# A change to a kernel

A Trainium2 kernel in raw Bass. Each change is traced through the code before it is run; then its result is given, and at the end why.

## The inputs

The reference program's inputs, by name, type and shape:

~~~text
r_ds_input: float32 [2048, 13]
r_sp_input: int32 [2048, 26]
L0_rec_emb_tables: float32 [26, 12500, 32]
L0_rec_lin_tables: float32 [26, 12500, 1]
L0_rec_lin_w: float32 [1, 13]
L0_rec_lin_b: float32 [1]
L0_rec_w1: float32 [256, 45]
L0_rec_b1: float32 [256]
L0_rec_w2: float32 [128, 256]
L0_rec_b2: float32 [128]
L0_rec_fw: float32 [1, 128]
L0_rec_fb: float32 [1]
~~~

## The kernel

This version passes the check below. Lines that stand in the diff are not repeated here, as marked.

~~~python
import concourse.bass as bass
from concourse import mybir
from contextlib import ExitStack
def build_deep_fm(nc, dense_rows, sparse, cols, table, tabs, w1x, w2t, b2c, fwc, wlx, out):
    fp32 = mybir.dt.float32
    bf16 = mybir.dt.bfloat16
    fp16 = mybir.dt.float16
    f32r = mybir.dt.float32r
    i32 = mybir.dt.int32
    ALU = mybir.AluOpType
# ... lines 11 to 17 stand in the diff
    W = table.shape[1]
    E = W - 1
    H1 = w1x.shape[1]
# ... lines 21 to 27 stand in the diff
    assert tabs.shape[2] == TW
# ... lines 29 to 67 stand in the diff
    ctx = ExitStack()
    with ctx:
        def sb(name, shape, dt=fp32):
            return ctx.enter_context(nc.sbuf_tensor(name, shape, dt))
        def pb(name, shape, dt=fp32):
            return ctx.enter_context(nc.psum_tensor(name, shape, dt))
        def sem(name):
            return ctx.enter_context(nc.semaphore(name))
        field_base = sb("field_base", [P, F], i32)
# ... lines 77 to 86 stand in the diff
        col_chunk = sb("col_chunk", [R, P], i32)
        col_code = sb("col_code", [R, 2, P], fp16)
        codes = [sb(f"codes{k}", [P, 2, N], fp16) for k in range(3)]
        distance = sb("distance", [P, ACT_GATES, N], bf16)
        gates = sb("gates", [P, SLOTS, N], f32r)
        key_i = sb("key_i", [P, 2, CHUNKS], i32)
        key_of = sb("key_of", [P, CHUNKS])
        minus_key = sb("minus_key", [P, CHUNKS])
        one = sb("one", [P, 1])
        part_i = sb("part_i", [P, 1], i32)
        sub_i = sb("sub_i", [P, 1], i32)
        sub_id = sb("sub_id", [P, 1])
        stage = sb("stage", [P, TW])
        high = [sb(f"high{k}", [P, CHUNKS, PARTS, M], f32r) for k in range(2)]
        low = [sb(f"low{k}", [P, CHUNKS, PARTS, M], f32r) for k in range(2)]
# ... lines 102 to 108 stand in the diff
        w2_sb = sb("w2_sb", [P, HC, H2])
# ... lines 110 to 129 stand in the diff
        made_ident = sem("made_ident")
        consts_made = sem("consts_made")
        fold_step = sem("fold_step")
        idx_step = sem("idx_step")
        idx_set = sem("idx_set")
# ... lines 135 to 140 stand in the diff
        act_gates = sem("act_gates")
        gates_used = sem("gates_used")
        picked = sem("picked")
        summed = sem("summed")
        picked_squared = sem("picked_squared")
        sq_summed = sem("sq_summed")
        gathered = [sem(f"gathered{k}") for k in range(RING)]
        gathered_end = sem("gathered_end")
        squared = sem("squared")
        reduced = sem("reduced")
        folded = sem("folded")
        sums_squared = sem("sums_squared")
        lin_copied = sem("lin_copied")
        x_made = sem("x_made")
        h1_done = sem("h1_done")
        h1_made = sem("h1_made")
        h2_done = sem("h2_done")
        h2_made = sem("h2_made")
        y_done = sem("y_done")
        y_made = sem("y_made")
        stored = sem("stored")
        block = ctx.enter_context(nc.Block())
        @block.sync
# ... lines 164 to 180 stand in the diff
                src = codes_dram[:, f * TILES + b * TB:f * TILES + (b + 1) * TB, :].rearrange("q t p -> q (t p)")
                sp.dma_start(codes[j % 3][:, :, :], src.unsqueeze(0).broadcast_to([P, 2, N])
                             ).then_inc(codes_in[j % 3], 16)
# ... lines 184 to 201 stand in the diff
            pool.iota(field_base[:, :], pattern=[[CATS, F]], base=0, channel_multiplier=0).then_inc(made_ids, 1)
            pool.iota(part_i[:, :], pattern=[[0, 1]], base=0, channel_multiplier=1).then_inc(made_ids, 1)
            pool.iota(key_i[:, 0, :], pattern=[[P, CHUNKS]], base=0, channel_multiplier=1).then_inc(made_ids, 1)
            pool.iota(key_i[:, 1, :], pattern=[[-P, CHUNKS]], base=0, channel_multiplier=-1).then_inc(made_ids, 1)
            pool.memset(ident[:, :], 0.0).then_inc(made_ident, 1)
            pool.wait_ge(made_ident, 1)
            pool.affine_select(out=ident[:, :], in_=ident[:, :], compare_op=ALU.not_equal, fill=1.0,
                               base=0, pattern=[[-1, P]], channel_multiplier=1).then_inc(made_ident, 1)
            for t in range(TILES):
                if t < 2:
                    pool.wait_ge(idx_set, t + 1)
# ... lines 213 to 220 stand in the diff
                    ).then_inc(gathered_end if t == LAST and g >= SPLIT else gathered[t % RING], 16)
        @block.vector
        def _(dve):
            def table_rows(step, t0, t1):
                c = slice(t0 * F, t1 * F)
                nc.vector.tensor_scalar(idx_wrap[:, c], idx_raw[:, c], 0, CATS, ALU.is_lt,
                                        ALU.mult).then_inc(idx_step, 1)
                dve.wait_ge(idx_step, step + 1)
                nc.vector.scalar_tensor_tensor(idx_wrap[:, c], idx_raw[:, c], CATS - 1, idx_wrap[:, c], ALU.min,
                                               ALU.add).then_inc(idx_step, 1)
                dve.wait_ge(idx_step, step + 2)
                nc.vector.scalar_tensor_tensor(
# ... lines 233 to 251 stand in the diff
                into = acc[:, b, :, :] if f == 0 else cand[j % 2][0:M, :, :]
                dve.wait_ge(gates_used, (j + 1) * CHUNKS)
                nc.vector.scalar_tensor_tensor(
                    into, codes[j % 3][0:M, SUB, :].unsqueeze(1).broadcast_to([M, PARTS, N]), sub_id[0:M, 0:1],
                    cand[j % 2][0:M, :, :], ALU.is_equal, ALU.mult).then_inc(picked, 1)
                if f > 0:
                    dve.wait_ge(picked, j + 1)
                    nc.vector.tensor_tensor(acc[:, b, :, :], acc[:, b, :, :], cand[j % 2][0:M, :, :],
                                            ALU.add).then_inc(summed, 1)
            def add_squares(j):
                f, b = JOBS[j]
                dve.wait_ge(picked_squared, j + 1)
                if f > 0:
# ... lines 265 to 289 stand in the diff
            nc.vector.scalar_tensor_tensor(col_wrap[:, :], col_raw[:, :], CATS - 1, col_wrap[:, :], ALU.min,
                                           ALU.add).then_inc(col_step, 1)
            dve.wait_ge(col_step, 2)
            nc.vector.tensor_scalar(col_raw[:, :], col_wrap[:, :], 0, None, ALU.max).then_inc(col_step, 1)
            dve.wait_ge(col_step, 3)
            nc.vector.tensor_scalar(col_hi[:, :], col_raw[:, :], 7, None, ALU.arith_shift_right).then_inc(col_step, 1)
            nc.vector.tensor_scalar(col_wrap[:, :], col_raw[:, :], P - 1, None, ALU.bitwise_and).then_inc(col_step, 1)
            dve.wait_ge(col_step, 5)
            nc.vector.tensor_scalar(col_raw[:, :], col_hi[:, :], 373, None, ALU.mult).then_inc(col_step, 1)
            dve.wait_ge(col_step, 6)
            nc.vector.tensor_scalar(col_chunk[:, :], col_raw[:, :], 12, None, ALU.arith_shift_right).then_inc(col_step, 1)
            dve.wait_ge(col_step, 7)
            nc.vector.scalar_tensor_tensor(col_code[:, KEY, :], col_chunk[:, :], P, col_wrap[:, :], ALU.mult,
# ... lines 303 to 377 stand in the diff
                    act.wait_ge(picked, j + 1)
                    nc.scalar.activation(sq_acc[:, b, :, :], acc[:, b, :, :], ACT.Square).then_inc(picked_squared, 1)
                else:
                    act.wait_ge(summed, j + 1 - BLOCKS)
                    nc.scalar.activation(cand[j % 2][0:M, :, :], cand[j % 2][0:M, :, :], ACT.Square).then_inc(picked_squared, 1)
            def square_rows(t, at, f0, f1):
                if at >= 1:
                    act.wait_ge(reduced, 2 * at)
                nc.scalar.activation(
                    squares[:, f0 * E:f1 * E].rearrange("p (f e) -> p f e", e=E),
                    rows[t % RING][:, f0 * W:f1 * W].rearrange("p (f w) -> p f w", w=W)[:, :, 0:E],
                    ACT.Square).then_inc(squared, 1)
# ... lines 390 to 398 stand in the diff
                nc.scalar.activation(h1[:, c, w], (H1A, H1B)[c][m][:, w], ACT.Relu).then_inc(h1_made, 1)
            def relu2(m):
                w = COLS[m]
                act.wait_ge(h2_done, m + 1)
# ... lines 403 to 479 stand in the diff
                f, b = JOBS[j]
                g = j * CHUNKS + k
                if k < DVE_GATES:
# ... lines 483 to 522 stand in the diff
            def layer2(m):
                w = COLS[m]
                pe.wait_ge(h1_made, m * HC + HC)
                for k in range(HC):
                    last = nc.tensor.matmul(H2P[m][:, w], w2_sb[:, k, :], h1[:, k, w], start=(k == 0), stop=(k == HC - 1))
                last.then_inc(h2_done, 1)
            def layer3(m):
                w = COLS[m]
                c = slice(BLOCK[m] * N + w.start, BLOCK[m] * N + w.stop)
# ... lines 532 to 537 stand in the diff
                elif j >= BLOCKS + 2:
                    pe.wait_ge(sq_summed, j - 1 - BLOCKS)
                for k in range(CHUNKS):
                    chunk(j, k)
                    if (j, k) in STEPS:
# ... lines 543 to 553 stand in the diff
                            layer3(m)
                        else:
# ... lines 556 to 579 stand in the diff
    import concourse.bacc as bacc
    from concourse.bass_utils import run_bass_kernel_spmd
    ds, sp, emb, lin, lin_w, lin_b, w1, b1, w2, b2, fw, fb = (np.asarray(a) for a in (
        r_ds_input, r_sp_input, L0_rec_emb_tables, L0_rec_lin_tables, L0_rec_lin_w, L0_rec_lin_b,
        L0_rec_w1, L0_rec_b1, L0_rec_w2, L0_rec_b2, L0_rec_fw, L0_rec_fb))
    B = sp.shape[0]
    F, C, E = emb.shape
    H1, H2 = w1.shape[0], w2.shape[0]
    P, M = 128, 7
    J, PARTS, CHUNKS = 11, 3, 9
    zero = np.zeros((1, H1), w1.dtype)
    one = np.ones((1, 1), w1.dtype)
    both = np.concatenate([emb, lin], axis=2)
    def by_lo(a):
        m, c, w = a.shape
        a = np.concatenate([a, np.zeros((m, CHUNKS * J * P - c, w), a.dtype)], axis=1)
        a = a.reshape(m, CHUNKS, J, P, PARTS, w // PARTS).transpose(0, 3, 1, 4, 2, 5)
        a = a.reshape(m, P, CHUNKS, PARTS, J * (w // PARTS))
        a = np.concatenate([a, np.zeros((m, P, CHUNKS, PARTS, 1), a.dtype)], axis=4)
        return np.ascontiguousarray(a).reshape(m, P, CHUNKS * PARTS * (J * (w // PARTS) + 1))
    arrays = {
        "dense_rows": np.concatenate([np.ascontiguousarray(ds.T), np.ones((2, B), ds.dtype)], axis=0),
        "sparse": np.ascontiguousarray(sp.reshape(B // P, P, F).transpose(1, 0, 2)).reshape(P, (B // P) * F),
# ... lines 603 to 613 stand in the diff
           for n, a in arrays.items()]
    out = nc.dram_tensor("out", (ds.shape[0], 1), mybir.dt.float32, kind="ExternalOutput").ap()
    build_deep_fm(nc, *aps, out)
    return run_bass_kernel_spmd(nc, [arrays], core_ids=[0]).results[0]["out"]
~~~

## The check

Each version is built for the chip and then run in the instruction-level simulator with its race detector on. The run must end, and the outputs must be finite and agree with the reference within bounds. A version can fail by a data race, a semaphore race, a deadlock, NaN or inf, wrong values, a read of memory that it has not written, or a refusal by the build. The simulator fills memory that was never written with NaN and refuses most reads of bytes that still belong to an earlier tile. The race detector takes semaphore waits and drains, with what follows from them, as order. Queue order serves between TensorE's matmuls and transposes, except in the row-tile case below; on another engine it does not order a compute instruction's write after an earlier compute instruction's read, whatever the distance. It also counts as data races, when nothing orders them, two engines on one PSUM bank and 32-partition quadrant, reads included; two matmuls from different row tiles of one tiling mode into one bank and quadrant; and two Pool instructions in which different Q7 cores both read or both write the same 16 partitions, the cores being counted from each operand's start partition. A wait on an engine's compute instruction covers its earlier compute instructions. Most reads of SBUF or PSUM bytes last written under another tensor's name are refused, padding included.

## Change 1, to the kernel above

~~~diff
--- before.py
+++ after.py
@@ -11,7 +11,7 @@
     ACT = mybir.ActivationFunctionType
     AX = mybir.AxisListType
     P = 128
-    X, B = dense_rows.shape[0] + 33, dense_rows.shape[1]
+    X, B = w1x.shape[0], dense_rows.shape[1]
     TILES = B // P
     F = sparse.shape[1] // TILES
     CATS = table.shape[0] // F
@@ -21,7 +21,6 @@
     H2 = w2t.shape[1]
     HC = H1 // P
     MMF = tabs.shape[0]
-    GF = F - MMF
     J, PARTS, CW, CHUNKS = 11, 3, 11, 9
     M = J * CW + 1
     TW = CHUNKS * PARTS * M
@@ -29,39 +28,42 @@
     TB = 4
     N = TB * P
     BLOCKS = TILES // TB
+    PEF = [MMF - 1, MMF - 1, MMF, MMF]
+    GF = [F - PEF[t // TB] for t in range(TILES)]
+    GMAX = max(GF)
+    SQ, SUM, BOTH = slice(0, E), slice(E, 2 * E), slice(E, E + W)
+    LIN = slice(2 * E, 2 * E + 1)
+    V = E + W
     RING = 3
     SLOTS = 18
     R = MMF * TILES
-    DVE_GATES = 5
+    DVE_GATES = 4
     ACT_GATES = CHUNKS - DVE_GATES
     FIRST_ACT = 2
     PIECES = 3
     PC = CHUNKS // PIECES
+    CS = PARTS * M
+    def casts_until(f, k):
+        return k + 1 if f == 0 else CHUNKS + (f - 1) * PIECES + k // PC + 1
     KEY, SUB = range(2)
-    JOBS = [(f, b) for f in range(MMF - 2) for b in range(BLOCKS)]
-    FULL = len(JOBS)
-    JOBS += [(MMF - 2, 0), (MMF - 2, 1), (MMF - 1, 0), (MMF - 1, 1),
-             (MMF - 2, 2), (MMF - 1, 2), (MMF - 2, 3), (MMF - 1, 3)]
+    JOBS = [(f, b) for f in range(MMF) for b in range(BLOCKS) if f < PEF[b]]
     NJ = len(JOBS)
-    LAST_OF = [JOBS.index((MMF - 1, b)) for b in range(BLOCKS)]
-    CASTS = {}
-    for f in range(1, MMF - 1):
-        for g in range(PIECES):
-            CASTS[(f - 1) * BLOCKS + g] = [(f, g)]
-    CASTS[FULL] = [(MMF - 1, 0), (MMF - 1, 1)]
-    CASTS[FULL + 1] = [(MMF - 1, 2)]
-    TILE_AT = {}
-    for t in range(12):
-        TILE_AT[2 * t + 2] = t
-    TILE_AT[25], TILE_AT[26], TILE_AT[27] = 12, 13, 14
+    FIRST_OF = [min(j for j, (g, b) in enumerate(JOBS) if g == f) for f in range(MMF)]
+    LAST_OF = [JOBS.index((PEF[b] - 1, b)) for b in range(BLOCKS)]
+    CASTS = {FIRST_OF[f - 1] + g: (f, g) for f in range(1, MMF) for g in range(PIECES)}
+    TILE_AT = {2 * t + 2: t for t in range(11)}
+    TILE_AT[23], TILE_AT[24], TILE_AT[25] = 11, 12, 13
     LAST = TILES - 1
-    SPLIT = GF - 4
+    SPLIT = GF[LAST] - 3
+    def gathered_until(t):
+        return 16 * sum(GF[u] for u in range(t % RING, t + 1, RING))
     F1, F2, L1A, L1B, L2, L3 = range(6)
-    J0 = FULL + 4
-    STEPS = {(J0, 0): (0, F1), (J0, 4): (0, F2), (J0, 7): (0, L1A), (J0 + 1, 0): (0, L1B), (J0 + 1, 2): (0, L2),
-             (J0 + 1, 4): (0, L3), (J0 + 1, 6): (1, F1), (J0 + 2, 0): (1, F2), (J0 + 2, 2): (1, L1A),
-             (J0 + 2, 4): (1, L1B), (J0 + 2, 6): (1, L2), (J0 + 2, 8): (1, L3), (J0 + 3, 0): (2, F1),
-             (J0 + 3, 2): (2, F2), (J0 + 3, 4): (2, L1A), (J0 + 3, 6): (2, L1B), (J0 + 3, 8): (2, L2)}
+    A0, A1 = LAST_OF[0] + 2, LAST_OF[0] + 3
+    STEPS = {(A0, 0): (0, F1), (A0, 2): (0, F2), (A0, 5): (0, L1A), (A0, 7): (0, L1B),
+             (A1, 0): (0, L2), (A1, 2): (0, L3), (A1, 4): (1, F1), (A1, 6): (1, F2),
+             (A1 + 1, 0): (1, L1A), (A1 + 1, 2): (1, L1B), (A1 + 1, 4): (1, L2), (A1 + 1, 6): (1, L3),
+             (NJ - 1, 6): (2, F1), (NJ - 1, 8): (2, F2)}
+    assert A1 + 1 == NJ - 2
     COLS = [slice(0, N)] * 3 + [slice(0, N - P), slice(N - P, N)]
     BLOCK = [0, 1, 2, 3, 3]
     codes_dram = nc.dram_tensor("codes_dram", (2, R, P), fp16).ap()
@@ -77,10 +79,9 @@
         idx_raw = sb("idx_raw", [P, TILES * F], i32)
         idx_wrap = sb("idx_wrap", [P, TILES * F], i32)
         row_idx = sb("row_idx", [P, TILES * F], i32)
-        rows = [sb(f"rows{k}", [P, GF * W]) for k in range(RING)]
-        squares = sb("squares", [P, GF * E])
-        g_sum = sb("g_sum", [P, TILES + 1, W])
-        g_sq = sb("g_sq", [P, TILES + 1, E])
+        rows = [sb(f"rows{k}", [P, GMAX * W]) for k in range(RING)]
+        squares = sb("squares", [P, GMAX * E])
+        sums = sb("sums", [P, TILES + 1, V])
         col_raw = sb("col_raw", [R, P], i32)
         col_wrap = sb("col_wrap", [R, P], i32)
         col_hi = sb("col_hi", [R, P], i32)
@@ -102,7 +103,9 @@
         acc = sb("acc", [M, BLOCKS, PARTS, N])
         sq_acc = sb("sq_acc", [M, BLOCKS, PARTS, N])
         ident = sb("ident", [P, P])
-        fold = sb("fold", [P, PARTS, W])
+        ident16 = sb("ident16", [P, P], fp16)
+        fold = sb("fold", [P, PARTS, V])
+        fold_sq = sb("fold_sq", [P, PARTS, E + 1])
         fold_part = sb("fold_part", [P, CW])
         xT = sb("xT", [X, B])
         w1_sb = sb("w1_sb", [X, H1])
@@ -110,20 +113,23 @@
         b2_sb = sb("b2_sb", [H2, 1])
         fw_sb = sb("fw_sb", [H2, 1])
         wl_sb = sb("wl_sb", [X, 1])
-        h1 = stage[:, 0:HC * N].rearrange("p (c n) -> p c n", n=N)
-        h2 = stage[:, HC * N:(HC + 1) * N]
-        sum_sq = stage[0:E, (HC + 1) * N:(HC + 2) * N]
-        y = stage[0:1, (HC + 2) * N:(HC + 2) * N + B] if TW >= (HC + 2) * N + B else sb("y", [1, B])
+        h1 = sb("h1", [P, HC, N])
+        h2 = sb("h2", [P, N])
+        sum_sq = sb("sum_sq", [2 * E, N])
+        y = sb("y", [1, 2, N])
         cand = [pb(f"cand{k}", [P, PARTS, N]) for k in range(2)]
         bank_a = pb("bank_a", [P, N])
         bank_b = pb("bank_b", [P, N])
-        SUM_BANK = [bank_b] * 3 + [bank_a] * 2
-        H1A, H1B, H2P, YP = ([bank_b] * 3 + [cand[k][:, q, :]] * 2 for k, q in ((0, 0), (0, 1), (0, 2), (1, 0)))
+        TOTAL = [bank_b, bank_b, bank_b, bank_a, cand[0][:, 1, :]]
+        H1A = [bank_b, bank_b, cand[0][:, 0, :], cand[1][:, 0, :], cand[1][:, 0, :]]
+        H1B = [bank_b, bank_b, cand[0][:, 1, :], cand[1][:, 1, :], cand[1][:, 1, :]]
+        H2P = [bank_b, bank_b, cand[0][:, 2, :], cand[1][:, 2, :], cand[1][:, 2, :]]
+        YP = [bank_b, bank_b, bank_b, cand[0][:, 0, :], cand[0][:, 2, :]]
         idx_in = sem("idx_in")
         cols_in = sem("cols_in")
         weights_in = sem("weights_in")
         stage_in = sem("stage_in")
-        first_in = [sem(f"first_in{g}") for g in range(PIECES)]
+        first_in = [sem(f"first_in{c}") for c in range(CHUNKS)]
         codes_out = sem("codes_out")
         codes_in = [sem(f"codes_in{k}") for k in range(3)]
         made_ids = sem("made_ids")
@@ -135,6 +141,7 @@
         col_step = sem("col_step")
         high_made = sem("high_made")
         low_made = sem("low_made")
+        key_spread = sem("key_spread")
         key_copied = sem("key_copied")
         distance_made = sem("distance_made")
         dve_gates = sem("dve_gates")
@@ -164,17 +171,16 @@
         def _(sp):
             sp.dma_start(idx_raw[:, :], sparse).then_inc(idx_in, 16)
             sp.dma_start(col_raw[:, :], cols).then_inc(cols_in, 16)
-            S = TW // PIECES
-            for g in range(PIECES):
-                sp.dma_start(stage[:, g * S:(g + 1) * S], tabs[0, :, g * S:(g + 1) * S]).then_inc(first_in[g], 16)
-            sp.dma_start(xT[W:X, :], dense_rows).then_inc(weights_in, 16)
+            for c in range(CHUNKS):
+                sp.dma_start(stage[:, c * CS:(c + 1) * CS], tabs[0, :, c * CS:(c + 1) * CS]).then_inc(first_in[c], 16)
+            sp.wait_ge(col_step, 9)
+            sp.dma_start(codes_dram.rearrange("q r p -> r q p"), col_code[:, :, :]).then_inc(codes_out, 16)
+            sp.dma_start(xT[V:X, :], dense_rows).then_inc(weights_in, 16)
             sp.dma_start(w1_sb[:, :], w1x).then_inc(weights_in, 16)
             sp.dma_start(w2_sb[:, :, :], w2t.rearrange("(c p) n -> p c n", p=P)).then_inc(weights_in, 16)
             sp.dma_start(b2_sb[:, :], b2c).then_inc(weights_in, 16)
             sp.dma_start(fw_sb[:, :], fwc).then_inc(weights_in, 16)
             sp.dma_start(wl_sb[:, :], wlx).then_inc(weights_in, 16)
-            sp.wait_ge(col_step, 9)
-            sp.dma_start(codes_dram.rearrange("q r p -> r q p"), col_code[:, :, :]).then_inc(codes_out, 16)
             sp.wait_ge(codes_out, 16)
             def load_codes(j):
                 f, b = JOBS[j]
@@ -184,18 +190,15 @@
             for j in range(3):
                 load_codes(j)
             for f in range(1, MMF):
-                sp.wait_ge(low_made, f * PIECES)
+                sp.wait_ge(low_made, casts_until(f - 1, CHUNKS - 1))
                 sp.dma_start(stage[:, :], tabs[f, :, :]).then_inc(stage_in, 16)
-                for j in range((f - 1) * BLOCKS + 3, min(f * BLOCKS + 3, NJ)):
+                for j in range(FIRST_OF[f - 1] + 3, min(FIRST_OF[f] + 3, NJ)):
                     sp.wait_ge(picked, j - 2)
                     load_codes(j)
-            for j in range((MMF - 1) * BLOCKS + 3, NJ):
-                sp.wait_ge(picked, j - 2)
-                load_codes(j)
             for m in range(BLOCKS + 1):
                 sp.wait_ge(y_made, m + 1)
                 c = slice(BLOCK[m] * N + COLS[m].start, BLOCK[m] * N + COLS[m].stop)
-                sp.dma_start(out[c, :].rearrange("n o -> o n"), y[:, c]).then_inc(stored, 16)
+                sp.dma_start(out[c, :].rearrange("n o -> o n"), y[:, m % 2, COLS[m]]).then_inc(stored, 16)
             sp.wait_ge(stored, 16 * (BLOCKS + 1))
         @block.gpsimd
         def _(pool):
@@ -213,8 +216,8 @@
                 if t >= RING:
                     pool.wait_ge(reduced, 2 * (t - RING + 1))
                 pool.nop(nofuse=True)
-                for g in range(GF):
-                    at = t * F + MMF + g
+                for g in range(GF[t]):
+                    at = t * F + F - GF[t] + g
                     pool.indirect_dma_start(
                         out=rows[t % RING][:, g * W:(g + 1) * W], out_offset=None, in_=table[:, :],
                         in_offset=bass.IndirectOffsetOnAxis(ap=row_idx[:, at:at + 1], axis=0),
@@ -233,19 +236,21 @@
                     row_idx[:, c].rearrange("p (t f) -> p t f", f=F), idx_wrap[:, c].rearrange("p (t f) -> p t f", f=F),
                     0, field_base[:, :].unsqueeze(1).broadcast_to([P, t1 - t0, F]), ALU.max, ALU.add).then_inc(idx_set, 1)
             def make_gates(j, k0, k1):
-                dve.wait_ge(key_copied, j + 1)
+                if j == 0:
+                    dve.wait_ge(key_spread, 1)
+                else:
+                    dve.wait_ge(key_copied, j)
                 for k in range(k0, k1):
                     g = j * CHUNKS + k
                     if g >= SLOTS:
                         dve.wait_ge(gates_used, g - SLOTS + 1)
                     nc.vector.tensor_scalar(gates[:, g % SLOTS, :], bank_a[:, :], key_of[:, k:k + 1], None,
                                             ALU.is_equal).then_inc(dve_gates, 1)
-            def low_piece(f, g):
-                dve.wait_ge(high_made, f * PIECES + g + 1)
-                c = slice(g * PC, (g + 1) * PC)
-                s = slice(g * PC * PARTS * M, (g + 1) * PC * PARTS * M)
-                nc.vector.tensor_tensor(low[f % 2][:, c, :, :].rearrange("p c q m -> p (c q m)"), stage[:, s],
-                                        high[f % 2][:, c, :, :].rearrange("p c q m -> p (c q m)"),
+            def low_piece(f, c0, c1):
+                dve.wait_ge(high_made, casts_until(f, c1 - 1))
+                nc.vector.tensor_tensor(low[f % 2][:, c0:c1, :, :].rearrange("p c q m -> p (c q m)"),
+                                        stage[:, c0 * CS:c1 * CS],
+                                        high[f % 2][:, c0:c1, :, :].rearrange("p c q m -> p (c q m)"),
                                         ALU.subtract).then_inc(low_made, 1)
             def pick(j):
                 f, b = JOBS[j]
@@ -265,25 +270,21 @@
                     nc.vector.tensor_tensor(sq_acc[:, b, :, :], sq_acc[:, b, :, :], cand[j % 2][0:M, :, :],
                                             ALU.add).then_inc(sq_summed, 1)
             def sum_rows(t, at, f0, f1):
-                nc.vector.tensor_reduce(g_sum[:, at, :], rows[t % RING][:, f0 * W:f1 * W]
+                nc.vector.tensor_reduce(sums[:, at, BOTH], rows[t % RING][:, f0 * W:f1 * W]
                                         .rearrange("p (f w) -> p w f", w=W), AX.X, ALU.add).then_inc(reduced, 1)
                 dve.wait_ge(squared, at + 1)
-                nc.vector.tensor_reduce(g_sq[:, at, :], squares[:, f0 * E:f1 * E]
+                nc.vector.tensor_reduce(sums[:, at, SQ], squares[:, f0 * E:f1 * E]
                                         .rearrange("p (f e) -> p e f", e=E), AX.X, ALU.add).then_inc(reduced, 1)
             def make_x(m):
                 w = COLS[m]
                 c = slice(BLOCK[m] * N + w.start, BLOCK[m] * N + w.stop)
                 dve.wait_ge(sums_squared, m + 1)
-                dve.wait_ge(folded, 2 * m + 2)
-                nc.vector.tensor_tensor(xT[0:E, c], sum_sq[:, w], bank_b[0:E, w], ALU.subtract).then_inc(x_made, 1)
+                nc.vector.tensor_tensor(xT[SUM, c], sum_sq[SUM, w], TOTAL[m][SQ, w], ALU.subtract).then_inc(x_made, 1)
             dve.wait_ge(idx_in, 16)
             dve.wait_ge(made_ids, 1)
             table_rows(0, 0, 1)
-            nc.vector.memset(one[:, :], 1.0).then_inc(consts_made, 1)
-            dve.wait_ge(made_ids, 4)
-            nc.vector.tensor_copy(key_of[:, :], key_i[:, 0, :]).then_inc(consts_made, 1)
-            nc.vector.tensor_copy(minus_key[:, :], key_i[:, 1, :]).then_inc(consts_made, 1)
-            nc.vector.tensor_scalar(sub_i[:, :], part_i[:, :], 373, None, ALU.mult).then_inc(consts_made, 1)
+            dve.wait_ge(made_ident, 2)
+            nc.vector.tensor_copy(ident16[:, :], ident[:, :]).then_inc(consts_made, 1)
             dve.wait_ge(cols_in, 16)
             nc.vector.tensor_scalar(col_wrap[:, :], col_raw[:, :], 0, CATS, ALU.is_lt, ALU.mult).then_inc(col_step, 1)
             dve.wait_ge(col_step, 1)
@@ -303,75 +304,89 @@
                                            ALU.add).then_inc(col_step, 1)
             nc.vector.scalar_tensor_tensor(col_code[:, SUB, :], col_chunk[:, :], -J, col_hi[:, :], ALU.mult,
                                            ALU.add).then_inc(col_step, 1)
+            dve.wait_ge(made_ids, 4)
+            nc.vector.tensor_copy(key_of[:, :], key_i[:, 0, :]).then_inc(consts_made, 1)
+            nc.vector.tensor_copy(minus_key[:, :], key_i[:, 1, :]).then_inc(consts_made, 1)
+            nc.vector.memset(one[:, :], 1.0).then_inc(consts_made, 1)
+            dve.wait_ge(consts_made, 4)
+            for k in range(CHUNKS):
+                low_piece(0, k, k + 1)
+                if k < DVE_GATES:
+                    make_gates(0, k, k + 1)
             table_rows(2, 1, TILES)
-            dve.wait_ge(consts_made, 4)
+            nc.vector.tensor_scalar(sub_i[:, :], part_i[:, :], 373, None, ALU.mult).then_inc(consts_made, 1)
+            dve.wait_ge(consts_made, 5)
             nc.vector.tensor_scalar(sub_i[:, :], sub_i[:, :], 12, None, ALU.arith_shift_right).then_inc(consts_made, 1)
-            dve.wait_ge(consts_made, 5)
+            dve.wait_ge(consts_made, 6)
             nc.vector.tensor_copy(sub_id[:, :], sub_i[:, :]).then_inc(consts_made, 1)
+            make_gates(1, 0, DVE_GATES)
             nc.vector.memset(fold[:, :, :], 0.0).then_inc(fold_step, 1)
-            dve.wait_ge(made_ident, 2)
+            nc.vector.memset(fold_sq[:, :, :], 0.0).then_inc(fold_step, 1)
             nc.vector.tensor_reduce(fold_part[:, :], ident[:, 0:J * CW].rearrange("p (s j) -> p j s", j=CW), AX.X,
                                     ALU.add).then_inc(fold_step, 1)
-            dve.wait_ge(fold_step, 2)
+            dve.wait_ge(fold_step, 3)
             for q in range(PARTS):
-                nc.vector.tensor_copy(fold[:, q, q * CW:(q + 1) * CW], fold_part[:, :]).then_inc(fold_step, 1)
-            dve.wait_ge(consts_made, 6)
-            low_piece(0, 0)
-            make_gates(0, 0, DVE_GATES)
-            low_piece(0, 1)
-            low_piece(0, 2)
-            make_gates(1, 0, DVE_GATES)
+                nc.vector.tensor_copy(fold[:, q, E + q * CW:E + (q + 1) * CW], fold_part[:, :]).then_inc(fold_step, 1)
+                nc.vector.tensor_copy(fold_sq[:, q, q * CW:(q + 1) * CW], fold_part[:, :]).then_inc(fold_step, 1)
+            nc.vector.memset(xT[SQ, :], 0.0).then_inc(fold_step, 1)
             dve.wait_ge(weights_in, 16 * 6)
-            nc.vector.tensor_scalar(w1_sb[0:E, :], w1_sb[0:E, :], 0.5, None, ALU.mult).then_inc(fold_step, 1)
+            nc.vector.tensor_scalar(w1_sb[SUM, :], w1_sb[SUM, :], 0.5, None, ALU.mult).then_inc(fold_step, 1)
+            dve.wait_ge(consts_made, 7)
             for j in range(NJ):
                 pick(j)
-                if j in (J0 + 1, J0 + 2):
-                    make_x(j - J0)
                 if j + 2 < NJ:
                     make_gates(j + 2, 0, 2)
                 add_squares(j)
                 if j + 2 < NJ:
                     make_gates(j + 2, 2, DVE_GATES)
-                for f, g in CASTS.get(j, ()):
-                    low_piece(f, g)
-                if j == J0 - 1:
-                    make_x(0)
+                if j in CASTS:
+                    f, g = CASTS[j]
+                    low_piece(f, g * PC, (g + 1) * PC)
+                if j == NJ - 1:
+                    make_x(2)
                 if j in TILE_AT:
                     t = TILE_AT[j]
-                    dve.wait_ge(gathered[t % RING], (t // RING + 1) * 16 * GF)
-                    sum_rows(t, t, 0, GF)
-            make_x(BLOCKS - 1)
-            dve.wait_ge(gathered[LAST % RING], (LAST // RING) * 16 * GF + 16 * SPLIT)
+                    dve.wait_ge(gathered[t % RING], gathered_until(t))
+                    sum_rows(t, t, 0, GF[t])
+                if j == A0 - 1:
+                    make_x(0)
+                if j == A1 - 1:
+                    make_x(1)
+            dve.wait_ge(gathered[(LAST - 1) % RING], gathered_until(LAST - 1))
+            sum_rows(LAST - 1, LAST - 1, 0, GF[LAST - 1])
+            make_x(3)
+            dve.wait_ge(gathered[LAST % RING], gathered_until(LAST) - 16 * (GF[LAST] - SPLIT))
             sum_rows(LAST, LAST, 0, SPLIT)
-            dve.wait_ge(gathered_end, 16 * (GF - SPLIT))
-            sum_rows(LAST, LAST + 1, SPLIT, GF)
+            dve.wait_ge(gathered_end, 16 * (GF[LAST] - SPLIT))
+            sum_rows(LAST, LAST + 1, SPLIT, GF[LAST])
             make_x(BLOCKS)
         @block.scalar
         def _(act):
-            def high_piece(f, g):
-                c = slice(g * PC, (g + 1) * PC)
-                s = slice(g * PC * PARTS * M, (g + 1) * PC * PARTS * M)
-                nc.scalar.copy(high[f % 2][:, c, :, :].rearrange("p c q m -> p (c q m)"), stage[:, s]
-                               ).then_inc(high_made, 1)
+            def high_piece(f, c0, c1):
+                nc.scalar.copy(high[f % 2][:, c0:c1, :, :].rearrange("p c q m -> p (c q m)"),
+                               stage[:, c0 * CS:c1 * CS]).then_inc(high_made, 1)
             def copy_keys(j):
                 act.wait_ge(codes_in[j % 3], 16 * (j // 3 + 1))
-                if j >= 1:
-                    act.wait_ge(dve_gates, j * DVE_GATES)
+                act.wait_ge(dve_gates, j * DVE_GATES)
                 nc.scalar.copy(bank_a[:, :], codes[j % 3][:, KEY, :]).then_inc(key_copied, 1)
+            def measure(j, k):
+                c = DVE_GATES + k
+                keys = bank_b[:, :] if j == 0 else codes[j % 3][:, KEY, :]
+                nc.scalar.activation(distance[:, k, :], keys, ACT.Square,
+                                     bias=minus_key[:, c:c + 1]).then_inc(distance_made, 1)
+            def clip(j, k):
+                g = j * CHUNKS + DVE_GATES + k
+                act.wait_ge(distance_made, j * ACT_GATES + k + 1)
+                if g >= SLOTS:
+                    act.wait_ge(gates_used, g - SLOTS + 1)
+                nc.scalar.activation(gates[:, g % SLOTS, :], distance[:, k, :], ACT.Relu, bias=one[:, 0:1],
+                                     scale=-1.0).then_inc(act_gates, 1)
             def make_gates(j, k0, k1):
-                if j >= 1:
-                    act.wait_ge(act_gates, (j - 1) * ACT_GATES + k1)
+                act.wait_ge(act_gates, (j - 1) * ACT_GATES + k1)
                 for k in range(k0, k1):
-                    c = DVE_GATES + k
-                    nc.scalar.activation(distance[:, k, :], codes[j % 3][:, KEY, :], ACT.Square,
-                                         bias=minus_key[:, c:c + 1]).then_inc(distance_made, 1)
-                act.wait_ge(distance_made, j * ACT_GATES + k1)
+                    measure(j, k)
                 for k in range(k0, k1):
-                    g = j * CHUNKS + DVE_GATES + k
-                    if g >= SLOTS:
-                        act.wait_ge(gates_used, g - SLOTS + 1)
-                    nc.scalar.activation(gates[:, g % SLOTS, :], distance[:, k, :], ACT.Relu, bias=one[:, 0:1],
-                                         scale=-1.0).then_inc(act_gates, 1)
+                    clip(j, k)
             def square_picked(j):
                 f, b = JOBS[j]
                 if f == 0:
@@ -390,9 +405,9 @@
             def square_sums(m):
                 w = COLS[m]
                 c = slice(BLOCK[m] * N + w.start, BLOCK[m] * N + w.stop)
-                act.wait_ge(folded, 2 * m + 1)
-                nc.scalar.activation(sum_sq[:, w], SUM_BANK[m][0:E, w], ACT.Square).then_inc(sums_squared, 1)
-                nc.scalar.copy(xT[E:W, c], SUM_BANK[m][E:W, w]).then_inc(lin_copied, 1)
+                act.wait_ge(folded, m + 1)
+                nc.scalar.activation(sum_sq[SUM, w], TOTAL[m][SUM, w], ACT.Square).then_inc(sums_squared, 1)
+                nc.scalar.copy(xT[LIN, c], TOTAL[m][LIN, w]).then_inc(lin_copied, 1)
             def relu1(m, c):
                 w = COLS[m]
                 act.wait_ge(h1_done, m * HC + c + 1)
@@ -403,77 +418,82 @@
                 nc.scalar.activation(h2[:, w], H2P[m][:, w], ACT.Relu, bias=b2_sb[:, 0:1]).then_inc(h2_made, 1)
             def sigmoid(m):
                 w = COLS[m]
-                c = slice(BLOCK[m] * N + w.start, BLOCK[m] * N + w.stop)
                 act.wait_ge(y_done, m + 1)
-                nc.scalar.activation(y[:, c], YP[m][0:1, w], ACT.Sigmoid).then_inc(y_made, 1)
-            act.wait_ge(first_in[0], 16)
-            high_piece(0, 0)
-            act.wait_ge(first_in[1], 16)
-            high_piece(0, 1)
-            act.wait_ge(first_in[2], 16)
-            high_piece(0, 2)
-            act.wait_ge(consts_made, 6)
-            copy_keys(0)
-            make_gates(0, 0, ACT_GATES)
+                if m >= 2:
+                    act.wait_ge(stored, 16 * (m - 1))
+                nc.scalar.activation(y[:, m % 2, w], YP[m][0:1, w], ACT.Sigmoid).then_inc(y_made, 1)
+            for c in range(CHUNKS):
+                act.wait_ge(first_in[c], 16)
+                if c == DVE_GATES:
+                    act.wait_ge(consts_made, 4)
+                    act.wait_ge(key_spread, 2)
+                if c >= DVE_GATES:
+                    measure(0, c - DVE_GATES)
+                high_piece(0, c, c + 1)
+                if c >= DVE_GATES:
+                    clip(0, c - DVE_GATES)
             copy_keys(1)
             make_gates(1, 0, ACT_GATES)
             act.wait_ge(weights_in, 16 * 6)
+            def square_tile(t):
+                act.wait_ge(gathered[t % RING], gathered_until(t))
+                square_rows(t, t, 0, GF[t])
             for j in range(NJ):
+                if j == A0:
+                    relu1(0, 1)
                 if j + 2 < NJ:
                     copy_keys(j + 2)
                     make_gates(j + 2, 0, FIRST_ACT)
-                if j == J0:
-                    relu1(0, 1)
+                if j == A1:
+                    relu1(1, 0)
                 square_picked(j)
-                if j in (J0 - 1, J0 + 2):
-                    square_sums(0 if j == J0 - 1 else 2)
-                if j == J0:
+                if j == A0:
                     relu2(0)
-                if j == J0 + 1:
-                    relu1(1, 0)
+                if j == A1:
+                    relu1(1, 1)
                 if j + 2 < NJ:
                     make_gates(j + 2, FIRST_ACT, ACT_GATES)
-                for f, g in CASTS.get(j, ()):
+                if j in CASTS:
+                    f, g = CASTS[j]
                     if g == 0:
                         act.wait_ge(stage_in, 16 * f)
                         if f >= 2:
-                            act.wait_ge(gates_used, (f - 1) * BLOCKS * CHUNKS)
-                    high_piece(f, g)
-                if j == J0:
+                            act.wait_ge(gates_used, FIRST_OF[f - 1] * CHUNKS)
+                    high_piece(f, g * PC, (g + 1) * PC)
+                if j == A0 - 1:
+                    square_sums(0)
+                if j == A0:
                     sigmoid(0)
-                if j == J0 + 1:
-                    relu1(1, 1)
+                if j == A1:
                     relu2(1)
-                if j == J0 + 2:
-                    relu1(2, 0)
-                    relu1(2, 1)
                 if j in TILE_AT:
-                    t = TILE_AT[j]
-                    act.wait_ge(gathered[t % RING], (t // RING + 1) * 16 * GF)
-                    square_rows(t, t, 0, GF)
-                if j == J0 - 1:
+                    square_tile(TILE_AT[j])
+                if j == A0 - 1:
                     relu1(0, 0)
-                if j == J0:
+                if j == A0:
                     square_sums(1)
-                if j == J0 + 1:
+                if j == A1:
                     sigmoid(1)
-                if j == J0 + 2:
-                    relu2(2)
+            square_sums(2)
+            relu1(2, 0)
+            relu1(2, 1)
+            relu2(2)
             sigmoid(2)
-            square_sums(BLOCKS - 1)
-            relu1(BLOCKS - 1, 0)
-            relu1(BLOCKS - 1, 1)
-            relu2(BLOCKS - 1)
-            sigmoid(BLOCKS - 1)
-            act.wait_ge(gathered[LAST % RING], (LAST // RING) * 16 * GF + 16 * SPLIT)
+            square_tile(LAST - 1)
+            square_sums(3)
+            relu1(3, 0)
+            relu1(3, 1)
+            relu2(3)
+            sigmoid(3)
+            act.wait_ge(gathered[LAST % RING], gathered_until(LAST) - 16 * (GF[LAST] - SPLIT))
             square_rows(LAST, LAST, 0, SPLIT)
-            act.wait_ge(gathered_end, 16 * (GF - SPLIT))
-            square_rows(LAST, LAST + 1, SPLIT, GF)
-            square_sums(BLOCKS)
-            relu1(BLOCKS, 0)
-            relu1(BLOCKS, 1)
-            relu2(BLOCKS)
-            sigmoid(BLOCKS)
+            act.wait_ge(gathered_end, 16 * (GF[LAST] - SPLIT))
+            square_rows(LAST, LAST + 1, SPLIT, GF[LAST])
+            square_sums(4)
+            relu1(4, 0)
+            relu1(4, 1)
+            relu2(4)
+            sigmoid(4)
         @block.tensor
         def _(pe):
             def chunk(j, k):
@@ -483,40 +503,36 @@
                     pe.wait_ge(dve_gates, j * DVE_GATES + k + 1)
                 else:
                     pe.wait_ge(act_gates, j * ACT_GATES + (k - DVE_GATES) + 1)
-                if b == 0 and k % PC == 0:
-                    pe.wait_ge(low_made, f * PIECES + k // PC + 1)
+                if j == FIRST_OF[f] and (f == 0 or k % PC == 0):
+                    pe.wait_ge(low_made, casts_until(f, k))
                 for q in range(PARTS):
                     for s, part in enumerate((high, low)):
                         last = nc.tensor.matmul(cand[j % 2][0:M, q, :], part[f % 2][:, k, q, :], gates[:, g % SLOTS, :],
                                                 start=(k == 0 and s == 0), stop=(k == CHUNKS - 1 and s == 1))
                 last.then_inc(gates_used, 1)
-            def fold_sum(m, tiles):
-                b, w, bank = BLOCK[m], COLS[m], SUM_BANK[m]
+            def fold_sums(m):
+                b, w = BLOCK[m], COLS[m]
+                pe.wait_ge(summed, LAST_OF[b] + 1 - BLOCKS)
                 for q in range(PARTS):
-                    nc.tensor.matmul(bank[0:W, w], fold[0:M, q, :], acc[:, b, q, w], start=(q == 0), stop=False)
-                pe.wait_ge(reduced, 2 * (tiles[-1] + 1) - 1)
-                fold_tiles(bank, g_sum, W, tiles).then_inc(folded, 1)
-            def fold_sq(m, tiles):
+                    nc.tensor.matmul(TOTAL[m][0:V, w], fold[0:M, q, :], acc[:, b, q, w], start=(q == 0), stop=False)
+            def fold_squares(m):
                 b, w = BLOCK[m], COLS[m]
-                if m < BLOCKS:
-                    pe.wait_ge(lin_copied, m + 1)
-                    pe.wait_ge(y_made, m)
+                pe.wait_ge(sq_summed, LAST_OF[b] + 1 - BLOCKS)
                 for q in range(PARTS):
-                    nc.tensor.matmul(bank_b[0:E, w], fold[0:M, q, 0:E], sq_acc[:, b, q, w], start=(q == 0), stop=False)
-                pe.wait_ge(reduced, 2 * (tiles[-1] + 1))
-                fold_tiles(bank_b, g_sq, E, tiles).then_inc(folded, 1)
-            def fold_tiles(bank, sums, width, tiles):
+                    nc.tensor.matmul(TOTAL[m][SQ, w], fold_sq[0:M, q, 0:E], sq_acc[:, b, q, w], start=False, stop=False)
+            def turn_sums(m, tiles):
                 for at in tiles:
                     t = min(at, LAST) % TB
-                    last = nc.tensor.matmul(bank[0:width, t * P:(t + 1) * P], sums[:, at, :], ident[:, :],
+                    pe.wait_ge(reduced, 2 * at + 2)
+                    last = nc.tensor.matmul(TOTAL[m][0:V, t * P:(t + 1) * P], sums[:, at, :], ident[:, :],
                                             start=False, stop=(at == tiles[-1]))
-                return last
+                last.then_inc(folded, 1)
             def layer1(m, k):
                 w = COLS[m]
                 c = slice(BLOCK[m] * N + w.start, BLOCK[m] * N + w.stop)
                 pe.wait_ge(lin_copied, m + 1)
                 pe.wait_ge(x_made, m + 1)
-                if k == 1 and m < BLOCKS - 1:
+                if k == 1 and m < 2:
                     pe.wait_ge(h1_made, m * HC + 1)
                 nc.tensor.matmul((H1A, H1B)[k][m][:, w], w1_sb[:, k * P:(k + 1) * P], xT[:, c], start=True,
                                  stop=True).then_inc(h1_done, 1)
@@ -532,6 +548,13 @@
                 pe.wait_ge(h2_made, m + 1)
                 nc.tensor.matmul(YP[m][0:1, w], wl_sb[:, :], xT[:, c], start=True, stop=False)
                 nc.tensor.matmul(YP[m][0:1, w], fw_sb[:, :], h2[:, w], start=False, stop=True).then_inc(y_done, 1)
+            pe.wait_ge(consts_made, 1)
+            pe.wait_ge(col_step, 9)
+            for bank in (bank_a, bank_b):
+                for t in range(TB):
+                    last = nc.tensor.matmul(bank[:, t * P:(t + 1) * P], ident16[0:TB, t:t + 1].broadcast_to([TB, P]),
+                                            col_code[0:TB, KEY, :], start=True, stop=True)
+                last.then_inc(key_spread, 1)
             for j in range(NJ):
                 if 2 <= j < BLOCKS + 2:
                     pe.wait_ge(picked, j - 1)
@@ -543,11 +566,10 @@
                         m, step = STEPS[j, k]
                         if step == F1:
                             pe.wait_ge(y_made, m)
-                            pe.wait_ge(summed, LAST_OF[m] + 1 - BLOCKS)
-                            fold_sum(m, list(range(m * TB, (m + 1) * TB)))
+                            fold_sums(m)
                         elif step == F2:
-                            pe.wait_ge(sq_summed, LAST_OF[m] + 1 - BLOCKS)
-                            fold_sq(m, list(range(m * TB, (m + 1) * TB)))
+                            fold_squares(m)
+                            turn_sums(m, range(m * TB, (m + 1) * TB))
                         elif step == L2:
                             layer2(m)
                         elif step == L3:
@@ -556,24 +578,25 @@
                             layer1(m, step - L1A)
                 if j == 0:
                     pe.wait_ge(weights_in, 16 * 6)
-                    pe.wait_ge(fold_step, 6)
+                    pe.wait_ge(fold_step, 11)
+            layer1(2, 0)
+            layer1(2, 1)
+            fold_sums(3)
+            layer2(2)
+            fold_squares(3)
             layer3(2)
-            b = BLOCKS - 1
-            pe.wait_ge(summed, NJ - BLOCKS)
-            fold_sum(b, list(range(b * TB, LAST)))
-            pe.wait_ge(sq_summed, NJ - BLOCKS)
-            fold_sq(b, list(range(b * TB, LAST)))
-            layer1(b, 0)
-            layer1(b, 1)
-            layer2(b)
-            layer3(b)
-            fold_sum(BLOCKS, [LAST, LAST + 1])
-            fold_sq(BLOCKS, [LAST, LAST + 1])
-            layer1(BLOCKS, 0)
-            layer1(BLOCKS, 1)
-            layer2(BLOCKS)
-            pe.wait_ge(y_made, BLOCKS)
-            layer3(BLOCKS)
+            turn_sums(3, range(LAST - 3, LAST))
+            fold_sums(4)
+            fold_squares(4)
+            layer1(3, 0)
+            layer1(3, 1)
+            layer2(3)
+            layer3(3)
+            turn_sums(4, [LAST, LAST + 1])
+            layer1(4, 0)
+            layer1(4, 1)
+            layer2(4)
+            layer3(4)
 def kernel(r_ds_input, r_sp_input, L0_rec_emb_tables, L0_rec_lin_tables, L0_rec_lin_w, L0_rec_lin_b,
            L0_rec_w1, L0_rec_b1, L0_rec_w2, L0_rec_b2, L0_rec_fw, L0_rec_fb):
     import numpy as np
@@ -603,11 +626,11 @@
         "cols": np.ascontiguousarray(sp[:, :M].T).reshape(M * (B // P), P),
         "table": both.reshape(F * C, E + 1),
         "tabs": by_lo(both[:M]),
-        "w1x": np.concatenate([w1.T[:E], zero, w1.T[E:], b1.reshape(1, H1), zero], axis=0),
+        "w1x": np.concatenate([np.zeros((E, H1), w1.dtype), w1.T[:E], zero, w1.T[E:], b1.reshape(1, H1), zero], axis=0),
         "w2t": np.ascontiguousarray(w2.T),
         "b2c": b2.reshape(H2, 1),
         "fwc": fw.reshape(H2, 1),
-        "wlx": np.concatenate([zero.reshape(H1, 1)[:E], one, lin_w.T, lin_b.reshape(1, 1), fb.reshape(1, 1)], axis=0),
+        "wlx": np.concatenate([np.zeros((2 * E, 1), w1.dtype), one, lin_w.T, lin_b.reshape(1, 1), fb.reshape(1, 1)], axis=0),
     }
     nc = bacc.Bacc("TRN2", target_bir_lowering=False, num_devices=1)
     aps = [nc.dram_tensor(n, a.shape, mybir.dt.from_np(a.dtype), kind="ExternalInput").ap()
~~~

### Trace

1. The diff, in order.
- Shapes: `X` from `w1x`; `PEF`, per-tile `GF`, `SQ/SUM/BOTH/LIN`, `V`; `DVE_GATES` 5 to 4; new `JOBS`, `CASTS`, `TILE_AT`, `STEPS`.
- Buffers: `sums` replaces `g_sum`/`g_sq`; `ident16`, `fold_sq`; own `h1`, `h2`, `sum_sq`, `y`; new PSUM lists `TOTAL`, `H1A`, `H1B`, `H2P`, `YP`.
- Semaphores: nine `first_in`, new `key_spread`.
- SP: the codes store to `codes_dram` moves before the weights; `load_codes` loop bounds change.
- Pool: per-tile gather count.
- DVE: `make_gates(0)` waits on `key_spread`; constants reordered; per-chunk `low_piece`.
- ACT: `copy_keys(0)` is removed; job 0 measures from `bank_b`.
- PE: key-spreading matmuls at the start; fold split into `fold_sums`, `fold_squares`, `turn_sums`; new tail.
- Host: zero rows in `w1x`, `wlx`.

2. Numbers. The old `TILE_AT` reaches 27 and covers 15 tiles plus LAST, so TILES=16, BLOCKS=4 and MMF=7. W=33, E=32, V=65, M=122. New NJ = 6*4+2 = 26; `FIRST_OF`=[0,4,8,12,16,20,24]; `LAST_OF`=[20,21,24,25]; A0=22, A1=23, and the assert gives 24==24. `CASTS` runs 0,1,2 up to 20,21,22.

3. Space: is SBUF still enough? Taking F=26 and H2=128, in bytes per partition: stage with high and low 65880; acc pair 49152; gates 36864; codes 6144; distance 5120; rows 7920; squares 2560; sums 4420; indices 5096; col buffers 2560; keys about 164; idents 768; folds 1220; xT 8192; w1 and w2 2048; h1, h2, sum_sq 8192; y 4096; small ones 12. The total is 210408 against about 208 KiB. It fits on those assumptions. PSUM is 3+3+1+1 = 8 banks.

4. Spreading matmuls: `ident16[0:TB, t:t+1].broadcast_to([TB, P])` against `col_code[0:TB, KEY, :]`, fp16, K=4. Output column block t holds `col_code[t]`, and rows 0..3 are field 0, tiles 0..3, which is job 0. Keys stay below 1152, exact in fp16. Each has `start=True` and nothing accumulates, so the bank-wide bit clear is harmless. PE waits `consts_made` 1 and `col_step` 9, which cover both operands.

5. Banks for job 0: DVE reads `bank_a` after `key_spread` 1 while PE writes `bank_b`; ACT reads `bank_b` after 2. `copy_keys(1)` writes `bank_a` after `dve_gates` 4. `make_gates(1)` waits `key_copied` 1, now shifted by one. Consistent.

6. Constants: `ident16` 1, `key_of` 2, `minus_key` 3, `one` 4, then 5, 6, 7 for the sub ids. The waits at 4, 5, 6, 7 match. `fold_step`: two memsets, `fold_part` 3, six copies 9, xT memset 10, w1 scale 11; PE waits 11. `low_made`: nine for f=0, then three per field, matching `casts_until(1, 8)`=12.

7. Removed `copy_keys(0)`: which waits went with it? Its first line is `act.wait_ge(codes_in[j % 3], 16 * (j // 3 + 1))`, for j=0 `codes_in[0]` at 16. Formerly DVE inherited that through `key_copied` 1 in `make_gates(0)`. Is `codes[0]` still read for job 0? `measure(0, k)` uses `bank_b`, and `make_gates(0)` uses `bank_a`. But `pick(0)` reads `codes[j % 3][0:M, SUB, :]`, that is `codes[0]`, written by the DMA of `load_codes(0)`.

8. What orders `pick(0)` after that DMA? `pick` waits only `gates_used` 9. PE's chunks 0..8 wait `dve_gates`, `act_gates` and `low_made`; job 0's gates derive from `col_code` through PSUM, not from `codes`. ACT's job 0 waits are `first_in`, `consts_made`, `key_spread` and `distance_made`. None reaches `codes_in[0]`.

9. Could a neighbouring wait close it? DVE runs `make_gates(1, ...)` before the loop, with `key_copied` 1, and ACT got there by `copy_keys(1)`, which waits `codes_in[1]` at 16. That is the next DMA on the same SP queue. The Trainium skill (DMA: Bandwidth & Descriptors) says completion is not FIFO per issuing engine. So `codes_in[1]` may not cover load 0. `weights_in` 96 belongs to earlier DMAs. The first wait on `codes_in[0]` is in `copy_keys(3)` at 32, which ACT reaches at j=1, and DVE first depends on it in `make_gates(3)`, after `pick(0)`.

10. Second pair: `load_codes(3)` rewrites `codes[0]` after `sp.wait_ge(picked, 1)`. `picked` 1 is that `pick(0)`, so if it is unordered, load 0 and load 3 are unordered too. The wait at 32 still needs both loads, so no mixed count meets it: load 6 comes only after `picked` 4, which follows `copy_keys(3)`.

11. Deadlock on the new schedule? At j=21 ACT runs `square_sums(0)`, needing `folded` 1 from PE at (22,2); job 22's gates were made at j=20. `relu1(0,0)` needs PE (22,5), which needs `x_made` 1 from DVE at the end of j=21. At j=23 `relu1(1,0)` needs (24,0); PE's entry to 24 needs `sq_summed` 19, job 22. At (25,6) `summed` 21 is job 24. DVE `make_x(2)` at j=25 waits `sums_squared` 3; ACT first squares tile 13, needing `reduced` 26 from tile 12 at j=24. No cycle.

12. Gather counts: `gathered_until(t)` sums GF over the same ring slot; the split tile subtracts 16*3 and `gathered_end` reaches 48. `rows` holds GMAX fields.

13. Tail banks: `H1A[2]` on `cand[0]` follows `sq_summed` 21 (job 24). `H1A[3]` on `cand[1]` follows `fold_squares(3)`, `sq_summed` 22. `TOTAL[4]`=`cand[0][:,1]` is written after `layer2(2)` waited for both relus of block 2. In `make_x`, SBUF at partition 32 and PSUM at 0 are different memories with one PSUM input. `xT[SQ]` is zeroed before use, and the zero rows of `w1x` and `wlx` match.

14. Weighing: values come out right whenever load 0 lands before `pick(0)`, which is likely in time, so wrong values or NaN are not the forecast. The order between the DMA write of `codes[0]` and the DVE read of its SUB half, if missing, is missing on every schedule. The one doubt is whether the detector takes two DMAs of one queue as ordered. A data race is forecast.

Verdict before the run: it fails with a data race (chance of passing: 12 in 100).

### Result

The version failed with a semaphore race.

~~~text
SemaphoreRace: Activation (I-2519) waits for semaphore $152 stored >= 16, which can be met by SP (I-134) (incremented it to 16) and also by SP (I-136) (incremented it to 32): on hardware the wait may pass after either.
~~~

## Trying a fix

The message concerns `stored`: I-134 brings it to 16 and I-136 to 32, the outputs of blocks 0 and 1. Change 1 gave `y` two slots and added `act.wait_ge(stored, 16 * (m - 1))`, so `sigmoid(2)` waits for 16 before rewriting slot 0. SP issues store 1 after `y_made` 2, without waiting for store 0, so increments of both can make up the 16 while store 0 still reads the slot. The waits at 32 and 48 share the slip. Let each store follow its predecessor's completion. One SP wait covers all three, without new semaphores or the space five slots need. Separately, steps 7 to 10 found that `pick(0)` lacks a wait on `codes_in[0]`; this remains, and the patch adds DVE's own wait before the loop.

~~~diff
--- before.py
+++ after.py
@@ -198,4 +198,5 @@
             for m in range(BLOCKS + 1):
                 sp.wait_ge(y_made, m + 1)
+                sp.wait_ge(stored, 16 * m)
                 c = slice(BLOCK[m] * N + COLS[m].start, BLOCK[m] * N + COLS[m].stop)
                 sp.dma_start(out[c, :].rearrange("n o -> o n"), y[:, m % 2, COLS[m]]).then_inc(stored, 16)
@@ -333,4 +334,5 @@
             nc.vector.tensor_scalar(w1_sb[SUM, :], w1_sb[SUM, :], 0.5, None, ALU.mult).then_inc(fold_step, 1)
             dve.wait_ge(consts_made, 7)
+            dve.wait_ge(codes_in[0], 16)
             for j in range(NJ):
                 pick(j)
~~~

Store m now follows the full count of store m - 1, so an uncounted increment comes after those that ACT counted. No cycle arises: `sigmoid(m)` needs only store m - 2. DVE's wait at 16 orders load 0 before `pick(0)`; load 3 follows `picked` 1, hence that wait. Load 0 depends on `codes_out`, not on later DVE work. Space is unchanged. The remaining risk is another fault in the rebuilt tail that the first message hid. Chance of passing: 83 in 100.

The patched version passed the check.

The pass confirms the cure for `stored`; the patched version was not run on a chip. `sp.wait_ge(stored, 16 * m)` adds more order than the slots need: adjacent stores use different `y` slots and output rows, yet can no longer overlap. One semaphore per slot would keep that overlap. The pass does not show that the check needs the DVE wait on `codes_in[0]`.

## Why change 1 failed

For a wait for at least a count, an uncounted increment is safe if it is ordered after the wait or after the increments counted. Store 1's was ordered after neither. The kernel before the change wrote each `y` column once and waited only for the total.

On a chip, the Trainium skill (DMA: Bandwidth & Descriptors) says that partial increments of DMAs sharing a semaphore can mix.

The trace in hindsight. No step visited the wait on `stored`. Step 1 lists `y` among the new buffers but not `act.wait_ge(stored, 16 * (m - 1))`, and step 13 checks the tail banks without the reuse of the `y` slots. Step 10 did ask the mixed-count question, but only of `codes_in`, where load 6 comes after the earlier wait. The same question for `stored` needed two printed lines: the sigmoid wait and SP's `y_made` wait, which lets store 1 out before store 0 has landed.

Steps 7 to 9 found that `pick(0)` no longer depends on `codes_in[0]`, and step 14 forecast a data race from it. The message named only `stored`, although `pick(0)` runs long before `sigmoid(2)`. The check's printed rule that a wait on an engine's compute instruction covers its earlier ones does not settle that pair: the loads are DMAs. Load 0's own semaphore at 16 is a sufficient wait.

To carry over. When a buffer becomes a ring, check each new reuse wait for an increment that it does not count and that is ordered neither after the wait nor after the increments that it counts. With such an increment, the count does not identify which transfer landed.
